# A change to a kernel

A Trainium2 kernel in raw Bass. Each change is traced through the code before it is run; then its result is given, and at the end why.

## The inputs

The reference program's inputs, by name, type and shape:

~~~text
L0_attn_hidden_states: float32 [32, 256, 128]
L0_attn_Wq: float32 [128, 128]
L0_attn_Wk: float32 [128, 128]
L0_attn_Wv: float32 [128, 128]
L0_attn_Wg: float32 [128, 128]
L0_attn_Wo: float32 [128, 128]
L0_attn_lepe_w: float32 [128, 1, 5]
L0_attn_lepe_b: float32 [128]
L0_ffn_W: float32 [128, 128]
L0_ffn_Wp: float32 [32, 128]
L0_ffn_bp: float32 [32]
L0_ffn_sim: float32 [32, 4]
L0_ffn_temp: float32 [1]
L0_ffn_Wd0: float32 [1, 128]
L0_ffn_Wu0: float32 [128, 1]
L0_ffn_Wd1: float32 [2, 128]
L0_ffn_Wu1: float32 [128, 2]
L0_ffn_Wd2: float32 [4, 128]
L0_ffn_Wu2: float32 [128, 4]
L0_ffn_Wd3: float32 [8, 128]
L0_ffn_Wu3: float32 [128, 8]
L1_attn_W: float32 [128, 384]
L1_attn_b: float32 [384]
L1_ffn_w_gate: float32 [16, 128]
L1_ffn_w1_e: float32 [16, 64, 128]
L1_ffn_w3_e: float32 [16, 64, 128]
L1_ffn_w2_e: float32 [16, 128, 64]
L1_ffn_w1_s: float32 [128, 128]
L1_ffn_w3_s: float32 [128, 128]
L1_ffn_w2_s: float32 [128, 128]
~~~

## The kernel

This version passes the check below. Parts that the changes do not touch are left out, as marked.

~~~python
from contextlib import ExitStack
import numpy as np
import concourse.bass as bass
from concourse import mybir
ALU = mybir.AluOpType
ACT = mybir.ActivationFunctionType
AX = mybir.AxisListType
F32 = mybir.dt.float32
F32R = mybir.dt.float32r
BF16 = mybir.dt.bfloat16
P = 128
SEQ = 256
TILES = 4
BLOCK = TILES * P
SEQS = BLOCK // SEQ
HEADS, HD = 8, 16
TAPS = 5
PROJ, RANKS = 32, (1, 2, 4, 8)
RANK_SUM, RANK_PAD = sum(RANKS), 16
SUB = 32
EXPERTS, GROUPS, EF = 16, 4, 64
CHUNKS = EXPERTS * EF // P
UNITS = P // EXPERTS
KV = P + HEADS
LOGITS = PROJ + len(RANKS)
ALLCH = CHUNKS + 1
EPS = 1e-5
CLAMP_MAX = float(np.log(1.0 / 0.01))
A_SCALE = HD ** -0.5
C_SCALE = P ** -0.5
MASKED = -9.0e15
WEIGHT_COLS = {}
CONST_COLS = {}
def _place(table, parts):
    at = 0
# ... lines 36 to 39 left out
N_WEIGHT = _place(WEIGHT_COLS, [("w1", ALLCH * P), ("w3", ALLCH * P), ("qk", 2 * P), ("g", P), ("v", P), ("base", P),
                                ("proj", PROJ), ("logit", len(RANKS)), ("down", RANK_PAD), ("cq", P), ("ck", P),
                                ("cv", P), ("gate", EXPERTS)])
W_LATE, W_SPLIT = WEIGHT_COLS["w3"][1], WEIGHT_COLS["v"][1]
W_SMALL = WEIGHT_COLS["down"][1] - WEIGHT_COLS["proj"][0]
N_CONST = _place(CONST_COLS, [("w2", ALLCH * P), ("sel_exp", CHUNKS * P), ("ident", P), ("wo", P), ("cos", BLOCK),
                              ("sin", BLOCK), ("hmask", P), ("hmask8", HEADS), ("taps", TAPS), ("tapb", 1),
                              ("bp", PROJ), ("bcq", 1), ("bck", 1), ("bcv", P), ("causal", P), ("order", len(RANKS)),
                              ("before", GROUPS * GROUPS), ("temp", 1), ("wp", P), ("sim", len(RANKS)),
                              ("bprep", P), ("ones", P), ("up", P), ("zero", TILES * EXPERTS),
# ... lines 50 to 55 stand in the diff
class Signal:
    def __init__(self, sem, per):
# ... lines 58 to 63 stand in the diff
    return not (isinstance(n, int) and n == 0)
def build(nc, x_dram, weight_dram, whole_dram, out_dram):
    blocks = x_dram.shape[0] // BLOCK
# ... lines 67 to 74 left out
    with ExitStack() as ctx:
        def sb(name, shape, dt=F32):
            return ctx.enter_context(nc.sbuf_tensor(name, shape, dt))
        def sig(name, per=1):
            return Signal(ctx.enter_context(nc.semaphore(name)), per)
        bank = [ctx.enter_context(nc.psum_tensor(f"bank{i}", [P, BLOCK], F32)) for i in range(8)]
        GB, UB, CB, YB = bank[0:4]
        A0, A1 = bank[4:6]
        B0, B1 = bank[6:8]
        w_raw = sb("w_raw", [P, N_WEIGHT])
        w_hi = sb("w_hi", [P, W_SPLIT], F32R)
        w_lo = sb("w_lo", [P, W_SPLIT], F32R)
        whole = sb("whole", [P, N_CONST])
        def hi(name, a=0, b=None):
            lo_, up_ = WEIGHT_COLS[name]
            return w_hi[:, lo_ + a:(up_ if b is None else lo_ + b)]
        def lo(name, a=0, b=None):
            lo_, up_ = WEIGHT_COLS[name]
            return w_lo[:, lo_ + a:(up_ if b is None else lo_ + b)]
        def by_unit(name):
            a, b = WEIGHT_COLS[name]
            return w_raw[:, a:a + CHUNKS * P].rearrange("p (e c r) -> p c e r", e=EXPERTS, r=UNITS)
        def routed(ap):
            return ap[:, 0:CHUNKS * P].rearrange("p (c e r) -> p c e r", e=EXPERTS, r=UNITS)
        def shared(name):
            a, b = WEIGHT_COLS[name]
            return w_raw[:, a + CHUNKS * P:b]
        def const(name, parts=P):
            a, b = CONST_COLS[name]
            return whole[0:parts, a:b]
        ident = const("ident")
        ident_b = sb("ident_b", [P, P], BF16)
        causal_b = sb("causal_b", [P, P], BF16)
        clamp_t = sb("clamp_t", [P, 1])
        escale = sb("escale", [P, 1])
        sim_sq = sb("sim_sq", [PROJ, 4])
        sim_n2 = sb("sim_n2", [PROJ, 4])
# ... lines 112 to 118 stand in the diff
        x0T_lo = sb("x0T_lo", [P, BLOCK], F32R)
        x3T_hi = [sb(f"x3T_hi{i}", [P, BLOCK], F32R) for i in range(2)]
        x3T_lo = [sb(f"x3T_lo{i}", [P, BLOCK], F32R) for i in range(2)]
# ... lines 122 to 125 left out
        v_one = sb("v_one", [P, TILES, KV])
# ... lines 127 to 132 left out
        vT = sb("vT", [P, SEQS, SEQ + 4])
        conv = sb("conv", [P, SEQS, SEQ])
# ... lines 135 to 146 left out
        proj_sq = sb("proj_sq", [P, TILES, PROJ])
# ... lines 148 to 154 stand in the diff
        lg_e = sb("lg_e", [P, TILES, 4])
        lg_sum = sb("lg_sum", [P, TILES])
        lw_max = sb("lw_max", [P, TILES])
        cand = sb("cand", [P, TILES, 4])
        cand_max = sb("cand_max", [P, TILES])
        first = sb("first", [P, TILES, 4])
# ... lines 161 to 171 stand in the diff
        row_sum = sb("row_sum", [P, TILES])
        row_inv = sb("row_inv", [P, TILES])
        probT = sb("probT", [P, SEQS, 3 * P])
# ... lines 175 to 200 left out
        comb = sb("comb", [P, TILES, P])
# ... lines 202 to 210 stand in the diff
        p_qk, p_v, p_g, p_kv = sig("p_qk", 2), sig("p_v"), sig("p_g"), sig("p_kv")
        p_qT, p_vT, p_num = sig("p_qT"), sig("p_vT"), sig("p_num", SEQS)
# ... lines 213 to 219 left out
        v_st = [sig(f"v_st{k}", TILES) for k in range(4)]
        g_ln = [sig(f"g_ln{k}", 10 if k == 0 else 11) for k in range(4)]
# ... lines 222 to 233 stand in the diff
        a_silu, v_gu, v_hid = sig("a_silu", ALLCH), sig("v_gu", ALLCH), sig("v_hid", CHUNKS)
        block = ctx.enter_context(nc.Block())
        @block.sync
        def _(sp):
            nc.sync.dma_start(whole[:, C_LATE:], whole_dram[:, C_LATE:]).then_inc(k_in.sem, 16)
# ... lines 239 to 244 stand in the diff
            for e in range(EXPERTS):
                rows, cols = e * EF % P, a + e * EF // P * P
# ... lines 247 to 266 left out
        def _(pe):
# ... lines 268 to 272 left out
            def tile(ap, t):
                return ap[:, t * P:(t + 1) * P]
            def transpose_tiles(out, src, eye, parts=P):
                for t in range(TILES):
                    last = nc.tensor.transpose(out[0:parts, t * P:(t + 1) * P], src(t), eye)
                return last
            def raw(name, a=0, b=None):
# ... lines 280 to 292 stand in the diff
                    pe.wait_ge(v_mix.sem, v_mix.at(n - 1))
# ... lines 294 to 299 stand in the diff
            def a_qk(n):
                for h, b in ((0, A0), (1, A1)):
# ... lines 302 to 310 left out
            def a_g_(n):
                pe.wait_ge(v_rope.sem, v_rope.at(n, 3))
                mm3(A0[:], hi("g"), lo("g"), x0T_hi[:], x0T_lo[:]).then_inc(p_g.sem, 1)
# ... lines 314 to 319 stand in the diff
                           start=i == 0, stop=i == 1)
                last.then_inc(p_kv.sem, 1)
# ... lines 322 to 338 left out
            def a_out(n):
                pe.wait_ge(g_oT.sem, g_oT.at(n))
                for t in range(TILES):
                    last = mm(tile(A1, t), tile(oT, t), const("wo"), start=True, stop=True)
                last.then_inc(p_y.sem, 1)
# ... lines 344 to 353 stand in the diff
                    last = mm(B0[:, t * w:(t + 1) * w], tile(xT[1], t), w_raw[:, a:b], start=True, stop=True)
# ... lines 355 to 395 stand in the diff
                    last.then_inc(p_pT.sem, 1)
            def c_av(n):
                pe.wait_ge(a_pT.sem, a_pT.at(n))
# ... lines 399 to 411 left out
            def d_cT(n):
# ... lines 413 to 415 left out
                transpose_tiles(CB, lambda t: comb[:, t], ident).then_inc(p_cT.sem, 1)
            def d_hidden(n, odd, c):
# ... lines 418 to 424 stand in the diff
                    pe.wait_ge(a_silu.sem, a_silu.at(n, c))
                w = c * P, (c + 1) * P
                mm3(GB[:], hi("w1", *w), lo("w1", *w), xh[:], xl[:]).then_inc(p_G.sem, 1)
# ... lines 428 to 430 left out
            def d_down(n, c):
# ... lines 432 to 435 left out
                if c == 0 and started(n):
# ... lines 437 to 447 stand in the diff
                if a: a_vT_(i)
                if d: d_hidden(i - 3, 1 - odd, 1)
                if c: c_pT(i - 2)
                if a: a_qk(i)
# ... lines 452 to 463 stand in the diff
                if a: a_num_(i)
# ... lines 465 to 471 left out
                if b: b_up(i - 1)
# ... lines 473 to 478 stand in the diff
                if b: c_xT(i - 1)
# ... lines 480 to 491 left out
        @block.scalar
# ... lines 493 to 514 stand in the diff
                    fn(x2[:, t, :], B1[:, t * P:(t + 1) * P], ACT.Identity, scale=rstd[1][:, t:t + 1],
                       bias=shift[1][:, t:t + 1]).then_inc(a_x2.sem, 1)
# ... lines 517 to 529 left out
            def a_vT_(n):
# ... lines 531 to 535 left out
                fn(neg_mean[:], v_sum[:], ACT.Copy, scale=-1.0 / SEQ).then_inc(a_mean.sem, 1)
                act.wait_ge(a_mean.sem, a_mean.at(n))
                for s in range(SEQS):
# ... lines 539 to 544 stand in the diff
                act.wait_ge(v_b.sem, v_b.at(n, B_LOGITS))
                fn(lg_e[:], lg_s[:], ACT.Exp).then_inc(a_b.sem, 1)
            def b_small(n):
                act.wait_ge(p_small.sem, p_small.at(n))
# ... lines 549 to 569 stand in the diff
                act.wait_ge(g_ln[2].sem, g_ln[2].at(n))
                for t in range(TILES):
                    fn(x3[odd][:, t, :], res[2][:, t, :], ACT.Identity, scale=rstd[2][:, t:t + 1],
                       bias=shift[2][:, t:t + 1]).then_inc(a_x3.sem, 1)
# ... lines 574 to 587 left out
            def d_silu(n, c):
# ... lines 589 to 591 left out
                fn(silu[:, c % 2], GB[:], ACT.Silu).then_inc(a_silu.sem, 1)
            def turn(i, odd):
# ... lines 594 to 599 stand in the diff
                if c: c_pT(i - 2)
                if d: d_silu(i - 3, 1)
                if b: copy_xT(i - 1, 1, B0)
                if b: b_small(i - 1)
# ... lines 604 to 612 stand in the diff
                if c: r_hi(i - 2, odd)
# ... lines 614 to 620 left out
# ... lines 621 to 626 stand in the diff
# ... lines 627 to 631 left out
        def _(dve):
            tt, ts, stt, red = (nc.vector.tensor_tensor, nc.vector.tensor_scalar, nc.vector.scalar_tensor_tensor,
# ... lines 634 to 668 stand in the diff
                return ap.rearrange("p (t d) -> p t d", t=TILES)
            def per_tile(ap, w=4):
                return ap.unsqueeze(2).broadcast_to([P, TILES, w])
            def all_tiles(ap, w=4):
                return ap.unsqueeze(1).broadcast_to([P, TILES, w])
# ... lines 674 to 712 left out
            def a_layer_norm(n):
                dve.wait_ge(g_ln[0].sem, g_ln[0].at(n))
                for t in range(TILES):
                    ts(x1[:, t, :], res[0][:, t, :], mean[0][:, t:t + 1], rstd[0][:, t:t + 1],
                       ALU.subtract, ALU.mult).then_inc(v_x1.sem, 1)
            def a_res(n, half):
# ... lines 719 to 761 stand in the diff
                       ret[:, :, e:e + 1].broadcast_to([P, TILES, k]), ALU.mult).then_inc(v_down.sem, 1)
                    at += k
                dve.wait_ge(v_down.sem, v_down.at(n, len(RANKS)))
# ... lines 765 to 806 left out
                    stt(groups(g_tie[:]), groups(g_diff[:]), 0.0, all_tiles(const("before"), GROUPS * GROUPS),
                        ALU.is_equal, ALU.mult).then_inc(v_r.sem, 1)
# ... lines 809 to 818 left out
            def b_res(n):
                dve.wait_ge(p_up.sem, p_up.at(n))
# ... lines 821 to 833 stand in the diff
                dve.wait_ge(v_rinv.sem, v_rinv.at(n))
                dve.wait_ge(p_av.sem, p_av.at(n))
# ... lines 836 to 887 left out
            def d_res(n, odd):
# ... lines 889 to 891 left out
                tt(res[3][:], x3[odd][:], tiles(YB[:]), ALU.add).then_inc(v_res[3].sem, 1)
# ... lines 893 to 898 stand in the diff
                if b: a_layer_norm(i - 1)
                if e: d_res(i - 4, odd)
# ... lines 901 to 914 stand in the diff
# ... lines 915 to 928 left out
# ... lines 929 to 934 stand in the diff
                if d: d_hid(i - 3, 7)
                if c: r_groups(i - 2, 4)
# ... lines 937 to 943 stand in the diff
# ... lines 944 to 947 left out
# ... lines 948 to 960 stand in the diff
                    tt(qk[:, 2 * h:2 * h + 2, :].rearrange("p t d -> p (t d)"), rope_c[:, h], rope_s[:, h],
                       ALU.add).then_inc(g_qk.sem, 1)
# ... lines 963 to 986 left out
            def b_norm(n):
                pool.wait_ge(v_b.sem, v_b.at(n, B_NORM2))
                tt(proj_rn[:], proj_n2c[:], const("neg_half"), ALU.pow).then_inc(g_b.sem, 1)
# ... lines 990 to 993 left out
            def x3_lo(n, odd):
                pool.wait_ge(a_xT[3].sem, a_xT[3].at(n))
                pool.wait_ge(a_x3h.sem, a_x3h.at(n))
                tt(x3T_lo[odd][:], xT[3][:], x3T_hi[odd][:].bitcast(F32), ALU.subtract).then_inc(g_x3l.sem, 1)
# ... lines 998 to 1003 stand in the diff
# ... lines 1004 to 1029 left out
    c["order"] = np.tile(np.arange(4, 0, -1), (P, 1))
    g = np.arange(GROUPS)
    c["before"] = np.tile((g[None, :] < g[:, None]).reshape(1, -1), (P, 1))
# ... lines 1033 to 1038 left out
        lo, up = CONST_COLS[name]
# ... lines 1040 to 1044 left out
        lo, up = table[name]
# ... lines 1046 to 1055 left out
    down = np.concatenate([moe("w2_e").transpose(0, 2, 1).reshape(EXPERTS * EF, P), moe("w2_s").T], axis=0)
    rows = lambda a: np.repeat(a.reshape(1, -1), P, axis=0)
    up = np.zeros((3, SUB, P), np.float32)
    up[:, 0:RANK_SUM] = np.concatenate([ffn(f"Wu{i}").T for i in range(4)], axis=0)
    up = up.reshape(3 * SUB, P)
# ... lines 1061 to 1066 left out
    whole = _constants()
# ... lines 1068 to 1086 left out
~~~

## The check

Each version is built for the chip and then run in the instruction-level simulator with its race detector on. The run must end, and the outputs must be finite and agree with the reference within bounds. A version can fail by a data race, a semaphore race, a deadlock, NaN or inf, wrong values, a read of memory that it has not written, or a refusal by the build. The simulator fills memory that was never written with NaN and refuses most reads of bytes that still belong to an earlier tile.

## Change 1, to the kernel above

~~~diff
--- before.py
+++ after.py
@@ -50,6 +50,10 @@
                               ("carry", TILES * EXPERTS), ("half", TILES), ("neg_half", TILES), ("quarter", TILES),
                               ("inv_p", TILES), ("eps", TILES)])
 C_LATE = CONST_COLS["sel_exp"][1]
+W_FFN = WEIGHT_COLS["base"][0], WEIGHT_COLS["down"][1]
+W_ATT = WEIGHT_COLS["cq"][0], WEIGHT_COLS["cv"][1]
+THIRD = 16
+HALF = 4 * THIRD
 LATE_LOADS = 2 + EXPERTS
 def n_is(n, least):
     return not isinstance(n, int) or n >= least
@@ -58,6 +62,8 @@
         self.sem, self.per = sem, per
     def at(self, n, k=None):
         return n * self.per + (self.per if k is None else k)
+def opening(i):
+    return isinstance(i, int) and i == 0
 def second(i):
     return isinstance(i, int) and i == 1
 def started(n):
@@ -112,7 +118,6 @@
         sim_rn = sb("sim_rn", [PROJ, 4])
         sim_s = sb("sim_s", [PROJ, 4])
         b_logit = sb("b_logit", [P, LOGITS])
-        bcq_s = sb("bcq_s", [P, 1])
         x_in = sb("x_in", [P, 2, TILES, P])
         xT = [sb(f"x{k}T", [P, BLOCK]) for k in range(4)]
         x0T_hi = sb("x0T_hi", [P, BLOCK], F32R)
@@ -148,7 +153,6 @@
         proj_n2 = sb("proj_n2", [P, TILES])
         proj_n2c = sb("proj_n2c", [P, TILES])
         proj_rn = sb("proj_rn", [P, TILES])
-        proj_b = sb("proj_b", [P, TILES, LOGITS])
         lg = sb("lg", [P, TILES, 4])
         lg_max = sb("lg_max", [P, TILES])
         lg_s = sb("lg_s", [P, TILES, 4])
@@ -161,11 +165,14 @@
         ret = sb("ret", [P, TILES, 4])
         small = sb("small", [P, TILES, W_SMALL])
         down_m = sb("down_m", [P, TILES, RANK_SUM])
-        down_x = sb("down_x", [P, TILES, 3, SUB])
-        downT = sb("downT", [3 * SUB, BLOCK], F32R)
-        up_x = sb("up_x", [3 * SUB, P], F32R)
+        down_x = sb("down_x", [P, TILES, 4, THIRD])
+        downT = sb("downT", [P, BLOCK // 2], F32R)
+        up_raw = sb("up_raw", [P, P])
+        up_h = sb("up_h", [P, P], F32R)
+        up_d = sb("up_d", [P, P])
+        up_x = sb("up_x", [P, P], F32R)
+        up_m = sb("up_m", [P, 3])
         cqT = sb("cqT", [P, BLOCK])
-        ckT = sb("ckT", [P, BLOCK])
         cv = sb("cv", [P, TILES, P])
         neg_max = sb("neg_max", [P, TILES])
         prob = sb("prob", [P, SEQS, 3 * P])
@@ -202,9 +209,17 @@
         silu = sb("silu", [P, 2, BLOCK])
         gu = sb("gu", [P, 2, BLOCK])
         hid = sb("hid", [P, 2, BLOCK])
+        centre = prob[:].rearrange("p s c -> p (s c)")[:, 0:3 * P]
+        pair_T = probT[:].rearrange("p s c -> p (s c)")[:, 0:2 * P]
         w_in, k_in, late_in, x_st = sig("w_in"), sig("k_in"), sig("late_in"), sig("x_st", 16)
         x_ld = [sig(f"x_ld{i}", 16) for i in range(2)]
-        setup_v, setup_a, setup_p, setup_g = sig("setup_v"), sig("setup_a"), sig("setup_p"), sig("setup_g")
+        up_in = sig("up_in", 6 * 16)
+        s_zero, s_small, s_norm, s_n2, s_pow = sig("s_zero", 4), sig("s_small", 5), sig("s_norm"), sig("s_n2"), sig("s_pow")
+        s_scale, s_sim, s_psim, s_logit = sig("s_scale"), sig("s_sim"), sig("s_psim"), sig("s_logit", 3)
+        s_high, s_low, s_late_h, s_late_l = sig("s_high"), sig("s_low"), sig("s_late_h", 4), sig("s_late_l", 4)
+        s_sum, s_ffn, s_bias, s_psum, s_att = sig("s_sum"), sig("s_ffn", 3), sig("s_bias", 3), sig("s_psum"), sig("s_att")
+        s_tr, s_wT, s_pair, s_pair_a = sig("s_tr"), sig("s_wT"), sig("s_pair"), sig("s_pair_a")
+        s_uph, s_up = sig("s_uph"), sig("s_up", 6)
         p_xT = [sig(f"p_x{k}T") for k in range(4)]
         a_xT = [sig(f"a_x{k}T") for k in range(4)]
         a_x0h, g_x0l, a_x3h, g_x3l = sig("a_x0h"), sig("g_x0l"), sig("a_x3h"), sig("g_x3l")
@@ -222,12 +237,12 @@
         v_x1, a_x2, a_x3 = sig("v_x1", TILES), sig("a_x2", TILES), sig("a_x3", TILES)
         a_x4 = sig("a_x4", TILES)
         p_small, p_dnT, p_up = sig("p_small"), sig("p_dnT"), sig("p_up")
-        B_NORM2, B_LOGITS = 4, 7
-        v_b, g_b, a_b, v_down, a_dnT = sig("v_b", 13), sig("g_b"), sig("a_b"), sig("v_down", len(RANKS) + 2), sig("a_dnT")
+        B_NORM2, B_LOGITS = 3, 6
+        v_b, g_b, a_b, v_down, a_dnT = sig("v_b", 12), sig("g_b"), sig("a_b"), sig("v_down", len(RANKS) + 2), sig("a_dnT")
         a_small = sig("a_small")
-        p_cq, p_ck, p_cv, p_s, p_pT, p_av = sig("p_cq"), sig("p_ck"), sig("p_cv"), sig("p_s", 2), sig("p_pT", 2), sig("p_av")
-        a_cq, a_ck, v_cv, v_max, a_exp, a_pT, v_rinv = (sig("a_cq"), sig("a_ck"), sig("v_cv"), sig("v_max", 4),
-                                                        sig("a_exp", 4), sig("a_pT", 2), sig("v_rinv"))
+        p_cq, p_cv, p_s, p_pT, p_av = sig("p_cq"), sig("p_cv"), sig("p_s", 2), sig("p_pT", 2), sig("p_av")
+        a_cq, a_cv, v_max, a_exp, a_pT, v_rinv = (sig("a_cq"), sig("a_cv"), sig("v_max", 4), sig("a_exp", 4),
+                                                  sig("a_pT", 2), sig("v_rinv"))
         R_MASKED, R_TOP = 13, 17
         p_gate, a_ez, v_r, p_cT = sig("p_gate"), sig("a_ez"), sig("v_r", 29), sig("p_cT")
         p_G, p_U, p_w2 = sig("p_G", ALLCH), sig("p_U", ALLCH), sig("p_w2", ALLCH)
@@ -239,6 +254,12 @@
             nc.sync.dma_start(x_in[:, 0], x_view[0]).then_inc(x_ld[0].sem, 16)
             nc.sync.dma_start(w_raw[:, W_LATE:], weight_dram[:, W_LATE:]).then_inc(w_in.sem, 16)
             nc.sync.dma_start(x_in[:, 1], x_view[1]).then_inc(x_ld[1].sem, 16)
+            a, b = CONST_COLS["up"]
+            sp.wait_ge(s_zero.sem, s_zero.at(0))
+            for u in range(2):
+                for part in range(3):
+                    at = u * HALF + part * THIRD
+                    nc.sync.dma_start(up_raw[at:at + THIRD], whole_dram[part * SUB:part * SUB + THIRD, a:b]).then_inc(up_in.sem, 16)
             nc.sync.dma_start(w_raw[:, 0:W_LATE], weight_dram[:, 0:W_LATE]).then_inc(late_in.sem, 16)
             a, b = CONST_COLS["w2"]
             nc.sync.dma_start(whole[:, a + CHUNKS * P:b], whole_dram[:, a + CHUNKS * P:b]).then_inc(late_in.sem, 16)
@@ -280,13 +301,26 @@
                 first, end = WEIGHT_COLS[name]
                 return w_raw[:, first + a:(end if b is None else first + b)]
             pe.wait_ge(k_in.sem, 16)
-            pe.wait_ge(setup_v.sem, 1)
-            mm(A0[0:PROJ, 0:4], const("ones", PROJ)[:, 0:PROJ], sim_sq[:], start=True, stop=True).then_inc(setup_p.sem, 1)
-            pe.wait_ge(setup_v.sem, 7)
-            mm(A1[:, 0:4], const("wp", PROJ), sim_s[:], start=True, stop=True)
-            mm(B0[:, 0:4], const("bprep", PROJ), sim_s[:], start=True, stop=True).then_inc(setup_p.sem, 1)
-            pe.wait_ge(setup_v.sem, 13)
-            pe.wait_ge(setup_a.sem, 4)
+            def s_norm_():
+                pe.wait_ge(s_small.sem, s_small.at(0))
+                mm(YB[0:PROJ, 0:4], const("ones", PROJ)[:, 0:PROJ], sim_sq[:], start=True, stop=True).then_inc(s_norm.sem, 1)
+            def s_logit_():
+                pe.wait_ge(s_sim.sem, s_sim.at(0))
+                mm(UB[:, 0:4], const("wp", PROJ), sim_s[:], start=True, stop=True)
+                mm(UB[:, 4:8], const("bprep", PROJ), sim_s[:], start=True, stop=True).then_inc(s_psim.sem, 1)
+            def s_ffn_():
+                pe.wait_ge(s_logit.sem, s_logit.at(0))
+                mm(GB[:, 0:W_FFN[1] - W_FFN[0]], const("ones"), w_raw[:, slice(*W_FFN)], start=True, stop=True).then_inc(s_sum.sem, 1)
+            def s_att_():
+                pe.wait_ge(s_bias.sem, s_bias.at(0))
+                mm(CB[:, 0:3 * P], const("ones"), centre, start=True, stop=True).then_inc(s_psum.sem, 1)
+            def s_turn():
+                pe.wait_ge(s_att.sem, s_att.at(0))
+                nc.tensor.transpose(YB[:, 0:P], raw("cq"), ident)
+                nc.tensor.transpose(YB[:, P:2 * P], raw("ck"), ident).then_inc(s_tr.sem, 1)
+            def s_pair_():
+                pe.wait_ge(s_wT.sem, s_wT.at(0))
+                mm(CB[:, 0:P], pair_T[:, 0:P], pair_T[:, P:2 * P], start=True, stop=True).then_inc(s_pair.sem, 1)
             def a_xT_(n, half, load):
                 pe.wait_ge(x_ld[half].sem, x_ld[half].at(load))
                 if started(n):
@@ -294,6 +328,8 @@
                 transpose_tiles(A0, lambda t: x_in[:, half, t], ident).then_inc(p_xT[0].sem, 1)
             def a_vT_(n):
                 pe.wait_ge(g_x0l.sem, g_x0l.at(n))
+                if not started(n):
+                    pe.wait_ge(s_low.sem, s_low.at(0))
                 if started(n):
                     pe.wait_ge(v_res[0].sem, v_res[0].at(n - 1))
                 mm3(A1[:], hi("v"), lo("v"), x0T_hi[:], x0T_lo[:]).then_inc(p_vT.sem, 1)
@@ -314,6 +350,8 @@
             def a_kv(n):
                 pe.wait_ge(g_qk.sem, g_qk.at(n))
                 pe.wait_ge(a_v.sem, a_v.at(n))
+                if not started(n):
+                    pe.wait_ge(s_zero.sem, s_zero.at(0, 2))
                 for s in range(SEQS):
                     for i in range(2):
                         last = mm(A1[:, s * SEQ:s * SEQ + KV], qk[:, 2 * s + i, P:2 * P], v_one[:, 2 * s + i, :],
@@ -344,10 +382,12 @@
             def b_xT(n):
                 pe.wait_ge(v_x1.sem, v_x1.at(n))
                 if started(n):
-                    pe.wait_ge(a_pT.sem, a_pT.at(n - 1, 1))
+                    pe.wait_ge(a_pT.sem, a_pT.at(n - 1))
                 transpose_tiles(B0, lambda t: x1[:, t], ident).then_inc(p_xT[1].sem, 1)
             def b_small(n):
                 pe.wait_ge(a_xT[1].sem, a_xT[1].at(n))
+                if not started(n):
+                    pe.wait_ge(s_ffn.sem, s_ffn.at(0))
                 a, b = WEIGHT_COLS["proj"][0], WEIGHT_COLS["down"][1]
                 w = b - a
                 for t in range(TILES):
@@ -355,41 +395,48 @@
                 last.then_inc(p_small.sem, 1)
             def b_dnT(n):
                 pe.wait_ge(v_down.sem, v_down.at(n))
-                transpose_tiles(B0, lambda t: down_x[:, t].rearrange("p a r -> p (a r)"), ident, parts=3 * SUB).then_inc(p_dnT.sem, 1)
+                for i in range(2):
+                    last = nc.tensor.transpose(tile(B0, i), down_x[:, 2 * i:2 * i + 2].rearrange("p t a r -> p (t a r)"), ident)
+                last.then_inc(p_dnT.sem, 1)
             def b_up(n):
                 pe.wait_ge(a_dnT.sem, a_dnT.at(n))
                 if started(n):
                     pe.wait_ge(a_ez.sem, a_ez.at(n - 1))
-                for t in range(TILES):
+                else:
+                    pe.wait_ge(s_up.sem, s_up.at(0))
+                for t in range(TILES):
+                    rows = slice(t % 2 * HALF, t % 2 * HALF + 3 * THIRD)
                     mm(tile(B1, t), tile(xT[1], t), raw("base"), start=True, stop=False)
-                    last = mm(tile(B1, t), tile(downT, t), up_x[:], start=False, stop=True)
+                    last = mm(tile(B1, t), tile(downT[rows], t // 2), up_x[rows], start=False, stop=True)
                 last.then_inc(p_up.sem, 1)
             def c_xT(n):
                 pe.wait_ge(a_x2.sem, a_x2.at(n))
                 transpose_tiles(B0, lambda t: x2[:, t], ident).then_inc(p_xT[2].sem, 1)
             def c_project(n):
                 pe.wait_ge(a_xT[2].sem, a_xT[2].at(n))
+                if not started(n):
+                    pe.wait_ge(s_pair_a.sem, s_pair_a.at(0))
                 mm(B1[:], raw("cq"), xT[2][:], start=True, stop=True).then_inc(p_cq.sem, 1)
-                mm(B0[:], raw("ck"), xT[2][:], start=True, stop=True).then_inc(p_ck.sem, 1)
             def c_value(n):
-                pe.wait_ge(a_cq.sem, a_cq.at(n))
-                for t in range(TILES):
-                    last = mm(tile(B1, t), tile(xT[2], t), raw("cv"), start=True, stop=True)
+                for t in range(TILES):
+                    last = mm(tile(B0, t), tile(xT[2], t), raw("cv"), start=True, stop=True)
                 last.then_inc(p_cv.sem, 1)
             def c_scores(n):
-                pe.wait_ge(a_ck.sem, a_ck.at(n))
-                for s, b in ((0, B0), (1, B1)):
+                if not started(n):
+                    pe.wait_ge(s_small.sem, s_small.at(0))
+                pe.wait_ge(a_cq.sem, a_cq.at(n))
+                for s, b in ((0, B1), (1, B0)):
                     if s == 1:
-                        pe.wait_ge(v_cv.sem, v_cv.at(n))
+                        pe.wait_ge(a_cv.sem, a_cv.at(n))
                     q0, q1 = tile(cqT, 2 * s), tile(cqT, 2 * s + 1)
-                    k0, k1 = tile(ckT, 2 * s), tile(ckT, 2 * s + 1)
-                    mm(b[:, 0:P], ident_b[:], causal_b[:], start=True, stop=False)
-                    mm(b[:, 0:P], q0, k0, start=False, stop=True)
-                    mm(b[:, P:2 * P], q1, k0, start=True, stop=True)
-                    mm(b[:, 2 * P:3 * P], ident_b[:], causal_b[:], start=True, stop=False)
+                    k0, k1 = tile(xT[2], 2 * s), tile(xT[2], 2 * s + 1)
+                    diagonal = b[:].rearrange("p (i w) -> p i w", w=2 * P)[:, :, 0:P]
+                    mm(diagonal, ident_b[:], causal_b[:].unsqueeze(1).broadcast_to([P, 2, P]), start=True, stop=False)
+                    mm(b[:, 0:P], q0, k0, start=False, stop=False)
+                    mm(b[:, P:2 * P], q1, k0, start=False, stop=False)
                     mm(b[:, 2 * P:3 * P], q1, k1, start=False, stop=True).then_inc(p_s.sem, 1)
             def c_pT(n):
-                for s, b in ((0, B0), (1, B1)):
+                for s, b in ((0, B1), (1, B0)):
                     pe.wait_ge(a_exp.sem, a_exp.at(n, 2 * s + 2))
                     for i in range(3):
                         last = nc.tensor.transpose(b[:, i * P:(i + 1) * P], prob[:, s, i * P:(i + 1) * P], ident)
@@ -418,7 +465,7 @@
                 xh, xl = x3T_hi[odd], x3T_lo[odd]
                 if c == 0 and not started(n):
                     pe.wait_ge(late_in.sem, LATE_LOADS * 16)
-                    pe.wait_ge(setup_v.sem, 13 + 4)
+                    pe.wait_ge(s_late_l.sem, s_late_l.at(0))
                 if c == 0:
                     pe.wait_ge(g_x3l.sem, g_x3l.at(n))
                 if c > 0 or started(n):
@@ -437,11 +484,14 @@
                     pe.wait_ge(v_res[3].sem, v_res[3].at(n - 1))
                 a = CONST_COLS["w2"][0] + c * P
                 for t in range(TILES):
-                    last = mm(tile(YB, t), tile(hid[:, c % 2], t), whole[:, a:a + P], start=c == 0 and t == 0, stop=c == CHUNKS and t == TILES - 1)
+                    last = mm(tile(YB, t), tile(hid[:, c % 2], t), whole[:, a:a + P],
+                              start=c == 0 and t == 0, stop=c == CHUNKS and t == TILES - 1)
                 last.then_inc(p_w2.sem, 1)
             def turn(i, odd, load=None):
                 a, b, c, d, e = live(i), live(i - 1), live(i - 2), live(i - 3), live(i - 4)
                 if a: a_xT_(i, odd, load)
+                if opening(i): s_norm_()
+                if opening(i): s_logit_()
                 if d: d_hidden(i - 3, 1 - odd, 0)
                 if d: d_cT(i - 3)
                 if c: c_scores(i - 2)
@@ -452,12 +502,15 @@
                 if c: c_av(i - 2)
                 if b: b_xT(i - 1)
                 if a: a_g_(i)
+                if opening(i): s_ffn_()
+                if opening(i): s_att_()
                 if d: d_down(i - 3, 0)
                 if b: b_small(i - 1)
                 if a: a_v_(i)
                 if d: d_hidden(i - 3, 1 - odd, 2)
                 if a: a_kv(i)
                 if a: a_qT_(i)
+                if opening(i): s_turn()
                 if d: d_hidden(i - 3, 1 - odd, 3)
                 if d: d_down(i - 3, 1)
                 if d: d_hidden(i - 3, 1 - odd, 4)
@@ -473,6 +526,7 @@
                 if d: d_hidden(i - 3, 1 - odd, 6)
                 if d: d_down(i - 3, 5)
                 if a: a_aT(i)
+                if opening(i): s_pair_()
                 if d: d_hidden(i - 3, 1 - odd, 7)
                 if d: d_down(i - 3, 6)
                 if d: d_hidden(i - 3, 1 - odd, 8)
@@ -493,22 +547,30 @@
         def _(act):
             fn = nc.scalar.activation
             act.wait_ge(k_in.sem, 16)
-            act.wait_ge(setup_v.sem, 2)
-            fn(escale[:], clamp_t[:], ACT.Exp).then_inc(setup_a.sem, 1)
-            fn(bcq_s[:], const("bcq"), ACT.Copy, scale=C_SCALE).then_inc(setup_a.sem, 1)
-            fn(up_x[:], const("up", 3 * SUB), ACT.Copy).then_inc(setup_a.sem, 1)
-            act.wait_ge(w_in.sem, 16)
-            fn(w_hi[:, W_LATE:], w_raw[:, W_LATE:W_SPLIT], ACT.Copy).then_inc(setup_a.sem, 1)
-            act.wait_ge(setup_a.sem, 4)
-            act.wait_ge(setup_v.sem, 13)
+            act.wait_ge(s_small.sem, s_small.at(0, 2))
+            fn(escale[:], clamp_t[:], ACT.Exp).then_inc(s_scale.sem, 1)
+            def split():
+                act.wait_ge(w_in.sem, 16)
+                fn(w_hi[:, W_LATE:], w_raw[:, W_LATE:W_SPLIT], ACT.Copy).then_inc(s_high.sem, 1)
+            def s_up_():
+                act.wait_ge(up_in.sem, up_in.at(0))
+                act.wait_ge(s_zero.sem, s_zero.at(0))
+                fn(up_h[:], up_raw[:], ACT.Copy).then_inc(s_uph.sem, 1)
+            def s_turn():
+                act.wait_ge(s_tr.sem, s_tr.at(0))
+                fn(pair_T, YB[:, 0:2 * P], ACT.Copy).then_inc(s_wT.sem, 1)
+            def s_pair_():
+                act.wait_ge(s_pair.sem, s_pair.at(0))
+                a, b = WEIGHT_COLS["cq"]
+                fn(w_raw[:, a:b], CB[:, 0:P], ACT.Copy, scale=C_SCALE).then_inc(s_pair_a.sem, 1)
             def split_late():
                 act.wait_ge(late_in.sem, LATE_LOADS * 16)
                 for name in ("w1", "w3"):
-                    fn(routed(hi(name)), by_unit(name), ACT.Copy).then_inc(setup_a.sem, 1)
-                    fn(hi(name, CHUNKS * P), shared(name), ACT.Copy).then_inc(setup_a.sem, 1)
+                    fn(routed(hi(name)), by_unit(name), ACT.Copy).then_inc(s_late_h.sem, 1)
+                    fn(hi(name, CHUNKS * P), shared(name), ACT.Copy).then_inc(s_late_h.sem, 1)
             def copy_xT(n, k, b):
                 act.wait_ge(p_xT[k].sem, p_xT[k].at(n))
-                fn(xT[k][:], b[:], ACT.Copy).then_inc(a_xT[k].sem, 1)
+                fn(xT[k][:], b[:], ACT.Identity, bias=const("ones")[:, 0:1]).then_inc(a_xT[k].sem, 1)
             def b_layer_norm(n):
                 act.wait_ge(g_ln[1].sem, g_ln[1].at(n))
                 for t in range(TILES):
@@ -539,6 +601,8 @@
                     fn(v_cent[:, s * SEQ:(s + 1) * SEQ], vT[:, s, 2:2 + SEQ], ACT.Identity,
                        bias=neg_mean[:, s:s + 1]).then_inc(a_cent.sem, 1)
             def a_tap0(n):
+                if not started(n):
+                    act.wait_ge(s_zero.sem, s_zero.at(0))
                 fn(conv[:], vT[:, :, 0:SEQ], ACT.Identity, scale=const("taps")[:, 0:1],
                    bias=const("tapb")).then_inc(a_tap.sem, 1)
             def b_exp(n):
@@ -549,21 +613,22 @@
                 fn(small[:].rearrange("p t c -> p (t c)"), B0[:, 0:TILES * W_SMALL], ACT.Copy).then_inc(a_small.sem, 1)
             def b_dnT(n):
                 act.wait_ge(p_dnT.sem, p_dnT.at(n))
-                fn(downT[:], B0[0:3 * SUB, :], ACT.Copy).then_inc(a_dnT.sem, 1)
+                fn(downT[:], B0[:, 0:2 * P], ACT.Copy).then_inc(a_dnT.sem, 1)
             def c_qkv(n):
                 act.wait_ge(p_cq.sem, p_cq.at(n))
-                fn(cqT[:], B1[:], ACT.Identity, scale=C_SCALE, bias=bcq_s[:]).then_inc(a_cq.sem, 1)
-                act.wait_ge(p_ck.sem, p_ck.at(n))
-                fn(ckT[:], B0[:], ACT.Identity, bias=const("bck")).then_inc(a_ck.sem, 1)
+                fn(cqT[:], B1[:], ACT.Copy).then_inc(a_cq.sem, 1)
+            def c_value(n):
+                act.wait_ge(p_cv.sem, p_cv.at(n))
+                fn(cv[:].rearrange("p t d -> p (t d)"), B0[:], ACT.Copy).then_inc(a_cv.sem, 1)
             def c_exp(n):
-                for s, b in ((0, B0), (1, B1)):
+                for s, b in ((0, B1), (1, B0)):
                     act.wait_ge(v_max.sem, v_max.at(n, 2 * s + 2))
                     for i, (a, w) in enumerate(((0, P), (P, 2 * P))):
                         t = 2 * s + i
                         fn(prob[:, s, a:a + w], b[:, a:a + w], ACT.Exp, bias=neg_max[:, t:t + 1],
                            accum_out=row_sum[:, t:t + 1]).then_inc(a_exp.sem, 1)
             def c_pT(n):
-                for s, b in ((0, B0), (1, B1)):
+                for s, b in ((0, B1), (1, B0)):
                     act.wait_ge(p_pT.sem, p_pT.at(n, s + 1))
                     fn(probT[:, s, :], b[:, 0:3 * P], ACT.Copy).then_inc(a_pT.sem, 1)
             def c_norm(n, odd):
@@ -594,6 +659,7 @@
                 a, b, c, d, e = live(i), live(i - 1), live(i - 2), live(i - 3), live(i - 4)
                 if d: d_silu(i - 3, 0)
                 if a: x0_hi(i)
+                if opening(i): split()
                 if second(i): split_late()
                 if c: c_exp(i - 2)
                 if a: a_vT_(i)
@@ -604,9 +670,12 @@
                 if a: a_g_(i)
                 if a: a_v_(i)
                 if a: a_tap0(i)
+                if opening(i): s_turn()
+                if opening(i): s_up_()
                 if d: d_silu(i - 3, 2)
                 if a: a_qT_(i)
                 if d: d_silu(i - 3, 3)
+                if opening(i): s_pair_()
                 if b: b_exp(i - 1)
                 if c: c_norm(i - 2, odd)
                 if d: d_silu(i - 3, 4)
@@ -621,6 +690,7 @@
                 if d: d_silu(i - 3, 8)
                 if b: copy_xT(i - 1, 2, B0)
                 if b: c_qkv(i - 1)
+                if b: c_value(i - 1)
             for i in range(LEAD):
                 turn(i, i % 2)
             with act.Fori(0, loops) as k:
@@ -634,35 +704,69 @@
                                 nc.vector.tensor_reduce)
             dve.wait_ge(k_in.sem, 16)
             sim = const("sim", PROJ)
-            tt(sim_sq[:], sim, sim, ALU.mult).then_inc(setup_v.sem, 1)
-            ts(clamp_t[:], const("temp"), CLAMP_MAX, None, ALU.min).then_inc(setup_v.sem, 1)
-            nc.vector.tensor_copy(ident_b[:], ident).then_inc(setup_v.sem, 1)
-            nc.vector.tensor_copy(causal_b[:], const("causal")).then_inc(setup_v.sem, 1)
-            dve.wait_ge(setup_p.sem, 1)
-            ts(sim_n2[:], A0[0:PROJ, 0:4], 1e-24, None, ALU.max).then_inc(setup_v.sem, 1)
-            nc.vector.memset(down_x[:], 0.0).then_inc(setup_v.sem, 1)
-            dve.wait_ge(setup_g.sem, 2)
-            dve.wait_ge(setup_a.sem, 1)
-            stt(sim_s[:], sim, escale[0:PROJ, 0:1], sim_rn[:], ALU.mult, ALU.mult).then_inc(setup_v.sem, 1)
-            dve.wait_ge(w_in.sem, 16)
-            dve.wait_ge(setup_a.sem, 4)
-            tt(w_lo[:, W_LATE:], w_raw[:, W_LATE:W_SPLIT], w_hi[:, W_LATE:].bitcast(F32), ALU.subtract).then_inc(setup_v.sem, 1)
-            dve.wait_ge(setup_p.sem, 2)
-            a, b = WEIGHT_COLS["logit"]
-            nc.vector.tensor_copy(w_raw[:, a:b], A1[:, 0:4]).then_inc(setup_v.sem, 1)
-            nc.vector.tensor_copy(b_logit[:, PROJ:LOGITS], B0[:, 0:4]).then_inc(setup_v.sem, 1)
-            nc.vector.tensor_copy(b_logit[:, 0:PROJ], const("bp")).then_inc(setup_v.sem, 1)
-            tt(up_x[SUB:2 * SUB], const("up")[SUB:2 * SUB], up_x[SUB:2 * SUB].bitcast(F32), ALU.subtract).then_inc(setup_v.sem, 1)
-            a, b = WEIGHT_COLS["base"]
-            tt(w_raw[:, a:b], w_raw[:, a:b], ident, ALU.add).then_inc(setup_v.sem, 1)
-            dve.wait_ge(setup_g.sem, 2 + 3)
-            dve.wait_ge(setup_v.sem, 13)
+            tt(sim_sq[:], sim, sim, ALU.mult).then_inc(s_small.sem, 1)
+            ts(clamp_t[:], const("temp"), CLAMP_MAX, None, ALU.min).then_inc(s_small.sem, 1)
+            nc.vector.tensor_copy(ident_b[:], ident).then_inc(s_small.sem, 1)
+            nc.vector.tensor_copy(causal_b[:], const("causal")).then_inc(s_small.sem, 1)
+            nc.vector.memset(down_x[:], 0.0).then_inc(s_small.sem, 1)
+            def w_cols(a, b):
+                return w_raw[:, a:b]
+            def split():
+                dve.wait_ge(w_in.sem, 16)
+                dve.wait_ge(s_high.sem, s_high.at(0))
+                tt(w_lo[:, W_LATE:], w_raw[:, W_LATE:W_SPLIT], w_hi[:, W_LATE:].bitcast(F32), ALU.subtract).then_inc(s_low.sem, 1)
+            def s_norm_():
+                dve.wait_ge(s_norm.sem, s_norm.at(0))
+                ts(sim_n2[:], YB[0:PROJ, 0:4], 1e-24, None, ALU.max).then_inc(s_n2.sem, 1)
+            def s_sim_():
+                dve.wait_ge(s_pow.sem, s_pow.at(0))
+                dve.wait_ge(s_scale.sem, s_scale.at(0))
+                stt(sim_s[:], sim, escale[0:PROJ, 0:1], sim_rn[:], ALU.mult, ALU.mult).then_inc(s_sim.sem, 1)
+            def s_logit_():
+                dve.wait_ge(s_psim.sem, s_psim.at(0))
+                dve.wait_ge(w_in.sem, 16)
+                nc.vector.tensor_copy(w_cols(*WEIGHT_COLS["logit"]), UB[:, 0:4]).then_inc(s_logit.sem, 1)
+                nc.vector.tensor_copy(b_logit[:, PROJ:LOGITS], UB[:, 4:8]).then_inc(s_logit.sem, 1)
+                nc.vector.tensor_copy(b_logit[:, 0:PROJ], const("bp")).then_inc(s_logit.sem, 1)
+            def s_ffn_():
+                dve.wait_ge(s_sum.sem, s_sum.at(0))
+                dve.wait_ge(s_logit.sem, s_logit.at(0))
+                w = w_cols(*W_FFN)
+                stt(w, GB[:, 0:W_FFN[1] - W_FFN[0]], -1.0 / P, w, ALU.mult, ALU.add).then_inc(s_ffn.sem, 1)
+                dve.wait_ge(s_ffn.sem, s_ffn.at(0, 1))
+                w = w_cols(WEIGHT_COLS["proj"][0], WEIGHT_COLS["logit"][1])
+                stt(w, b_logit[:], 1.0 / P, w, ALU.mult, ALU.add).then_inc(s_ffn.sem, 1)
+                w = w_cols(*WEIGHT_COLS["base"])
+                tt(w, w, ident, ALU.add).then_inc(s_ffn.sem, 1)
+            def s_bias_():
+                dve.wait_ge(w_in.sem, 16)
+                for i, (name, bias) in enumerate((("cq", "bcq"), ("ck", "bck"))):
+                    stt(centre[:, i * P:(i + 1) * P], ident, const(bias), w_cols(*WEIGHT_COLS[name]), ALU.mult, ALU.subtract).then_inc(s_bias.sem, 1)
+                stt(centre[:, 2 * P:3 * P], const("bcv"), 1.0 / P, w_cols(*WEIGHT_COLS["cv"]), ALU.mult, ALU.subtract).then_inc(s_bias.sem, 1)
+            def s_att_():
+                dve.wait_ge(s_psum.sem, s_psum.at(0))
+                w = w_cols(*W_ATT)
+                stt(w, CB[:, 0:3 * P], 1.0 / P, w, ALU.mult, ALU.add).then_inc(s_att.sem, 1)
+            def s_up_():
+                up = lambda k: dve.wait_ge(s_up.sem, s_up.at(0, k))
+                m8 = const("hmask8")
+                tt(up_m[:, 0:1], m8[:, 1:2], m8[:, 5:6], ALU.add).then_inc(s_up.sem, 1)
+                up(1)
+                ts(up_m[:, 1:2], up_m[:, 0:1], 1.0 / A_SCALE, None, ALU.mult).then_inc(s_up.sem, 1)
+                up(2)
+                ts(up_m[:, 2:3], up_m[:, 1:2], -1.0, 1.0, ALU.mult, ALU.add).then_inc(s_up.sem, 1)
+                dve.wait_ge(s_uph.sem, s_uph.at(0))
+                tt(up_d[:], up_raw[:], up_h[:].bitcast(F32), ALU.subtract).then_inc(s_up.sem, 1)
+                up(4)
+                ts(up_d[:], up_d[:], up_m[:, 1:2], None, ALU.mult).then_inc(s_up.sem, 1)
+                up(5)
+                stt(up_x[:], up_h[:].bitcast(F32), up_m[:, 2:3], up_d[:], ALU.mult, ALU.add).then_inc(s_up.sem, 1)
             def split_late():
                 dve.wait_ge(late_in.sem, LATE_LOADS * 16)
-                dve.wait_ge(setup_a.sem, 4 + 4)
+                dve.wait_ge(s_late_h.sem, s_late_h.at(0))
                 for name in ("w1", "w3"):
-                    tt(routed(lo(name)), by_unit(name), routed(hi(name).bitcast(F32)), ALU.subtract).then_inc(setup_v.sem, 1)
-                    tt(lo(name, CHUNKS * P), shared(name), hi(name, CHUNKS * P).bitcast(F32), ALU.subtract).then_inc(setup_v.sem, 1)
+                    tt(routed(lo(name)), by_unit(name), routed(hi(name).bitcast(F32)), ALU.subtract).then_inc(s_late_l.sem, 1)
+                    tt(lo(name, CHUNKS * P), shared(name), hi(name, CHUNKS * P).bitcast(F32), ALU.subtract).then_inc(s_late_l.sem, 1)
             def heads(ap):
                 return ap.rearrange("p (h d) -> p h d", d=HD)
             def tiles(ap):
@@ -719,43 +823,41 @@
                 dve.wait_ge(p_y.sem, p_y.at(n))
                 tt(res[0][:], x_in[:, half], tiles(A1[:]), ALU.add).then_inc(v_res[0].sem, 1)
                 norm_stats(0, n)
-            def b_norm(n, part):
+            def b_norm(n):
                 bb = lambda k: dve.wait_ge(v_b.sem, v_b.at(n, k))
-                if part == 0:
-                    dve.wait_ge(a_small.sem, a_small.at(n))
-                    tt(proj_b[:], small[:, :, 0:LOGITS], all_tiles(b_logit[:], LOGITS), ALU.add).then_inc(v_b.sem, 1)
-                if part == 1:
-                    bb(1)
-                    tt(proj_sq[:], proj_b[:, :, 0:PROJ], proj_b[:, :, 0:PROJ], ALU.mult).then_inc(v_b.sem, 1)
-                    bb(2)
-                    red(proj_n2[:], proj_sq[:], AX.X, ALU.add).then_inc(v_b.sem, 1)
-                    bb(3)
-                    ts(proj_n2c[:], proj_n2[:], 1e-24, None, ALU.max).then_inc(v_b.sem, 1)
+                dve.wait_ge(a_small.sem, a_small.at(n))
+                tt(proj_sq[:], small[:, :, 0:PROJ], small[:, :, 0:PROJ], ALU.mult).then_inc(v_b.sem, 1)
+                bb(1)
+                red(proj_n2[:], proj_sq[:], AX.X, ALU.add).then_inc(v_b.sem, 1)
+                bb(2)
+                ts(proj_n2c[:], proj_n2[:], 1e-24, None, ALU.max).then_inc(v_b.sem, 1)
             def b_logits(n):
                 bb = lambda k: dve.wait_ge(v_b.sem, v_b.at(n, k))
                 dve.wait_ge(g_b.sem, g_b.at(n))
-                tt(lg[:], proj_b[:, :, PROJ:LOGITS], per_tile(proj_rn[:]), ALU.mult).then_inc(v_b.sem, 1)
+                tt(lg[:], small[:, :, PROJ:LOGITS], per_tile(proj_rn[:]), ALU.mult).then_inc(v_b.sem, 1)
+                bb(4)
+                red(lg_max[:], lg[:], AX.X, ALU.max).then_inc(v_b.sem, 1)
                 bb(5)
-                red(lg_max[:], lg[:], AX.X, ALU.max).then_inc(v_b.sem, 1)
-                bb(6)
                 tt(lg_s[:], lg[:], per_tile(lg_max[:]), ALU.subtract).then_inc(v_b.sem, 1)
             def b_first(n):
                 bb = lambda k: dve.wait_ge(v_b.sem, v_b.at(n, k))
+                bb(6)
+                stt(cand[:], lg_s[:], 0.0, all_tiles(const("order")), ALU.is_equal, ALU.mult).then_inc(v_b.sem, 1)
                 bb(7)
-                stt(cand[:], lg_s[:], 0.0, all_tiles(const("order")), ALU.is_equal, ALU.mult).then_inc(v_b.sem, 1)
+                red(cand_max[:], cand[:], AX.X, ALU.max).then_inc(v_b.sem, 1)
                 bb(8)
-                red(cand_max[:], cand[:], AX.X, ALU.max).then_inc(v_b.sem, 1)
-                bb(9)
                 tt(first[:], cand[:], per_tile(cand_max[:]), ALU.is_equal).then_inc(v_b.sem, 1)
             def b_weigh(n):
                 bb = lambda k: dve.wait_ge(v_b.sem, v_b.at(n, k))
+                if not started(n):
+                    dve.wait_ge(s_small.sem, s_small.at(0))
                 dve.wait_ge(a_b.sem, a_b.at(n))
                 red(lg_sum[:], lg_e[:], AX.X, ALU.add).then_inc(v_b.sem, 1)
+                bb(10)
+                nc.vector.reciprocal(lw_max[:], lg_sum[:]).then_inc(v_b.sem, 1)
                 bb(11)
-                nc.vector.reciprocal(lw_max[:], lg_sum[:]).then_inc(v_b.sem, 1)
+                tt(ret[:], first[:], per_tile(lw_max[:]), ALU.mult).then_inc(v_b.sem, 1)
                 bb(12)
-                tt(ret[:], first[:], per_tile(lw_max[:]), ALU.mult).then_inc(v_b.sem, 1)
-                bb(13)
                 at = 0
                 for e, k in enumerate(RANKS):
                     tt(down_m[:, :, at:at + k], small[:, :, PROJ + 4 + at:PROJ + 4 + at + k],
@@ -821,13 +923,10 @@
                 for t in range(TILES):
                     nc.vector.bn_stats(stats[1][:, t, :], B1[:, t * P:(t + 1) * P]).then_inc(v_st[1].sem, 1)
             def c_max(n):
-                for s, b in ((0, B0), (1, B1)):
+                for s, b in ((0, B1), (1, B0)):
                     dve.wait_ge(p_s.sem, p_s.at(n, s + 1))
                     for i, (a, w) in enumerate(((0, P), (P, 2 * P))):
                         red(neg_max[:, 2 * s + i:2 * s + i + 1], b[:, a:a + w], AX.X, ALU.max, negate=True).then_inc(v_max.sem, 1)
-            def c_value(n):
-                dve.wait_ge(p_cv.sem, p_cv.at(n))
-                tt(cv[:], tiles(B1[:]), const("bcv").unsqueeze(1).broadcast_to([P, TILES, P]), ALU.add).then_inc(v_cv.sem, 1)
             def c_res(n):
                 dve.wait_ge(a_exp.sem, a_exp.at(n))
                 nc.vector.reciprocal(row_inv[:], row_sum[:]).then_inc(v_rinv.sem, 1)
@@ -893,6 +992,11 @@
                 norm_stats(3, n)
             def turn(i, odd):
                 a, b, c, d, e = live(i), live(i - 1), live(i - 2), live(i - 3), live(i - 4)
+                if opening(i): s_norm_()
+                if opening(i): s_sim_()
+                if opening(i): split()
+                if opening(i): s_logit_()
+                if opening(i): s_bias_()
                 if d: d_gu(i - 3, 0)
                 if c: c_max(i - 2)
                 if d: d_hid(i - 3, 0)
@@ -901,14 +1005,15 @@
                 if a: a_rope(i)
                 if c: c_res(i - 2)
                 if d: d_gu(i - 3, 1)
-                if b: b_norm(i - 1, 0)
                 if d: d_hid(i - 3, 1)
                 if d: d_gu(i - 3, 2)
-                if b: b_norm(i - 1, 1)
+                if b: b_norm(i - 1)
                 if d: d_hid(i - 3, 2)
                 if d: d_gu(i - 3, 3)
                 if b: b_logits(i - 1)
+                if opening(i): s_att_()
                 if a: a_kv(i)
+                if opening(i): s_ffn_()
                 if d: d_hid(i - 3, 3)
                 if b: b_first(i - 1)
                 if b: b_weigh(i - 1)
@@ -929,6 +1034,7 @@
                 if c: r_groups(i - 2, 2)
                 if d: d_hid(i - 3, 6)
                 if a: a_mix(i)
+                if opening(i): s_up_()
                 if second(i): split_late()
                 if c: r_groups(i - 2, 3)
                 if d: d_gu(i - 3, 7)
@@ -937,7 +1043,6 @@
                 if d: d_gu(i - 3, 8)
                 if a: a_res(i, odd)
                 if c: r_combine(i - 2)
-                if b: c_value(i - 1)
             for i in range(LEAD):
                 turn(i, i % 2)
             with dve.Fori(0, loops) as k:
@@ -948,13 +1053,14 @@
         @block.gpsimd
         def _(pool):
             tt = nc.gpsimd.tensor_tensor
+            nc.gpsimd.memset(up_raw[:], 0.0).then_inc(s_zero.sem, 1)
+            nc.gpsimd.memset(v_one[:, :, P:KV], 1.0).then_inc(s_zero.sem, 1)
+            nc.gpsimd.memset(vT[:, :, 0:2], 0.0).then_inc(s_zero.sem, 1)
+            nc.gpsimd.memset(vT[:, :, SEQ + 2:SEQ + 4], 0.0).then_inc(s_zero.sem, 1)
             pool.wait_ge(k_in.sem, 16)
-            nc.gpsimd.memset(v_one[:, :, P:KV], 1.0).then_inc(setup_g.sem, 1)
-            pool.wait_ge(setup_v.sem, 5)
-            tt(sim_rn[:], sim_n2[:], const("neg_half", PROJ), ALU.pow).then_inc(setup_g.sem, 1)
-            nc.gpsimd.memset(vT[:, :, 0:2], 0.0).then_inc(setup_g.sem, 1)
-            nc.gpsimd.memset(vT[:, :, SEQ + 2:SEQ + 4], 0.0).then_inc(setup_g.sem, 1)
-            nc.gpsimd.memset(conv[:], 0.0).then_inc(setup_g.sem, 1)
+            def s_pow_():
+                pool.wait_ge(s_n2.sem, s_n2.at(0))
+                tt(sim_rn[:], sim_n2[:], const("neg_half", PROJ), ALU.pow).then_inc(s_pow.sem, 1)
             def a_rope(n):
                 for h in range(2):
                     pool.wait_ge(v_rope.sem, v_rope.at(n, 3 * h + 3))
@@ -998,6 +1104,7 @@
             def turn(i, odd):
                 a, b, c, d, e = live(i), live(i - 1), live(i - 2), live(i - 3), live(i - 4)
                 if a: x0_lo(i)
+                if opening(i): s_pow_()
                 if a: a_rope(i)
                 if c: ln_of(2, i - 2)
                 if b: b_norm(i - 1)
~~~

### Trace

1. The diff in order.
- Constants and helpers: `W_FFN`, `W_ATT`, `THIRD`, `HALF`, `opening`.
- Buffers: `bcq_s`, `proj_b` and `ckT` go. `down_x` becomes [P,4,4,16] and `downT` [P,256]. `up_raw/up_h/up_d/up_m` and the aliases `centre` (in `prob`) and `pair_T` (in `probT`) arrive, and `up_x` becomes [P,P].
- Semaphores: `setup_*` is split into `s_*`; `v_b` goes 13→12; `a_cv` replaces `v_cv`; `p_ck`/`a_ck` go.
- SP: six DMAs into `up_raw`.
- PE: setup moves into turn 0 on YB, UB, GB, CB. `b_dnT`, `b_up`, `c_*` change and B0/B1 swap.
- ACT: `copy_xT` adds a bias of ones; `split`, `s_turn`, `s_up_`, `s_pair_`, `c_value` are new.
- DVE: weight centring, `s_up_`, renumbered `b_*`; `c_value` goes.
- Pool: memsets move first, the `conv` memset goes, `s_pow_` is new.

2. Does `bias=const("ones")[:, 0:1]` corrupt `xT[1]`? x1 is `(res-mean)*rstd`, so its channel sum is zero. `s_ffn_` turns W into W − colsum/P, whose column sums are 0. Then (x+1)·W' = x·W. Adding `b_logit/P` on 128 rows makes 1·W' the bias, which replaces the removed `proj_b` addition. `down` gets no bias. `base` then gets ident: (x+1)·(W'+I) = xW + x + 1. The extra constant 1 per row is removed by the next layer norm, whose statistics read B1.

3. `xT[2]`: `centre` holds diag(bcq) − cq, diag(bck) − ck and bcv/P − cv. Ones times that gives bias − colsum, and `stt(w, CB..., 1.0/P, w, mult, add)` yields column sums equal to the bias. Width is 384 fp32, within one bank. Values agree.

4. Pair product: `YB` receives cq^T and ck^T. `mm(CB, pair_T[:,0:P], pair_T[:,P:2P])` = cq·ck^T, scaled once by C_SCALE into the cq columns. `mm(B1, raw("cq"), xT[2])` gives (x cq ck^T)^T, and the score with `xT[2]` as moving operand is x cq ck^T x^T. Orientation is right.

5. Is `copy_xT` also used for k=0 or k=3, where gate and expert weights are not centred? The printed calls are k=1 and k=2 only. The bodies of `x0_hi` and `r_hi` are left out, so this stays an open risk with no printed fault.

6. Turn 0 by hand for deadlock. Pool does four memsets (`s_zero`=4). SP has issued x_in and w_raw before waiting for 4. PE `a_xT_` → ACT `x0_hi` → Pool `x0_lo` → `s_pow_`. PE `s_norm_` waits `s_small` 5; DVE gives `s_n2`; Pool gives `s_pow`; with `s_scale`, DVE gives `s_sim`; PE gives `s_psim`. DVE `split` needs `s_high`, which ACT gives after `x0_hi`. PE `a_vT_` waits `s_low`, which does not need `a_vT_`. DVE `s_bias_` comes before rope. PE `s_ffn_` and `s_att_` follow `a_g_`, which needs `v_rope` from the earlier `a_rope`. DVE `s_att_` needs `s_psum`, issued before PE `a_kv`. PE `s_turn` follows. No cycle.

7. ACT `s_pair_` waits for PE after `a_aT`. Could `a_aT` need a later ACT instruction? The later printed ACT calls are for b, c and d. Lines 614–620 are left out; seven b, c, d calls, among them `d_silu` 5, 6 and 7, could fill them, but this is not shown.

8. Setup bank reuse. YB: DVE reads it into `sim_n2` before `s_att`, which PE waits for before `s_turn`. CB: DVE's read precedes `s_att` and ACT's read precedes `s_pair_a`, awaited in `c_project`. GB and UB are covered by `s_ffn` at 3 in `b_small(0)`. YB's ACT read is covered by `s_wT`. The d stage starts at turn 3. `prob` and `probT` are first rewritten at turn 2, after `p_s`/`p_pT` from PE, whose matmuls complete in program order.

9. c stage banks. `c_project` waits `a_xT[2]`, so B0 is read out and B1 was released through `a_x2`. `c_value` then writes B0, legal for the same reason. `c_scores` on B1 waits `a_cq`, on B0 waits `a_cv`. `b_xT` now waits both `a_pT` increments because B0 is drained second. `cv` is rewritten only after `p_cv(n+1)`, which PE issues after `c_av(n)`.

10. Accumulation: `diagonal` covers columns 0–127 and 256–383 with start=True. The Trainium skill's PSUM page says the first matmul clears the bits of the whole bank and sets those of the columns it writes, so q0k0 and q1k1 add to the mask. In columns 128–255 the bit is clear, so start=False overwrites. Correct.

11. `down_x` transposes: 2 tiles × 64 = 128 rows, and B0 uses 256 columns. `b_up` reads rows 0–47 or 64–111 of both operands at matching starts. Are row tiles 0 and 64 in flight together into B1? The tensor engine tiling and PSUM material warns that different row tiles may collide in one bank. Between them stands a K=128 `base` matmul that occupies all rows, so they are never neighbours.

12. `up_x`: parts lie at 0, 16, 32 and 64, 80, 96. The mask adds head columns 1 and 5, rows 16–31 and 80–95 if `hmask8` holds A_SCALE at its head's rows (definition left out); times 4 gives 1. The mix keeps high parts elsewhere and the difference there. Gap rows are zeroed before the DMAs by `s_zero` 4. `s_up` steps 1, 2, 4, 5 are awaited before use, and PE waits 6. `up_in` is waited for in full at 96.

13. `v_b`: norm 1–3, logits 4–6, first 7–9, weigh 10–12. Waits bb(4), bb(5), bb(6), bb(7), bb(8), bb(10), bb(11), bb(12) match, as do `B_NORM2`=3 and `B_LOGITS`=6. `small` now feeds `lg` directly and lives until `v_down`, before the next PE `b_dnT` and `b_small`.

14. Removed waits. `ident_b`/`causal_b`: `c_scores` waits `s_small` 5. `v_one`: `a_kv` waits `s_zero` 2. `vT` pads: `a_tap0` waits 4, and it writes all of `conv`, so that memset is not needed. The `down_x` memset: `b_weigh` waits. Late splits: `s_late_h` 4 and `s_late_l` 4. Gate columns in `w_raw` are covered through `s_logit`, whose DVE side waited for `w_in`. SBUF shrinks overall.

15. Weighing. No printed line fails. The riskiest new access is the +1 in `copy_xT`, closed for k=1 and 2 by the centring in `s_ffn_` and `s_att_`; the residual risk is the unseen k=0/3 path, which would give wrong values. The forecast is a pass.

Verdict before the run: it passes the check (chance of passing: 72 in 100).

### Result

The version failed with a data race.

~~~text
PsumBankConflict: PSUM bank conflict (core 0): PE WRITE(bank7) and the earlier PE WRITE(bank7) both use PSUM bank 7, partitions 0-31, and nothing orders them: the earlier instruction is PE instruction #104 and engine PE is only synchronized with PE instructions through #102. PSUM collision: two Tensor Engine matmuls from different row tiles (stationary operands at SBUF partitions 0 and 64, tiling mode 64x128) write the same PSUM bank quadrant (partitions 0-127 and 0-127) without ordering. The PE array runs different row tiles of one tiling mode concurrently; on trn2 this is NRT error 1004 (PSUM_COLLISION) at 4 or more fp32 columns per matmul and silently wrong sums at 1-2 columns.
Prior Instruction I-297 :  PE Matmult out=[dt.float32@bank7_set:[[512, 128], [1, 128]]] in=[dt.float32r@up_x_set:[[128, 48], [1, 128]], dt.float32r@downT_set:[[256, 48], [1, 128]]] start_tensor_calc=False stop_tensor_calc=True tile_size=(64, 128) tile_position=(0, 0) 
Current Instruction I-299 :  PE Matmult out=[dt.float32@bank7_set+128:[[512, 128], [1, 128]]] in=[dt.float32r@up_x_set+8192:[[128, 48], [1, 128]], dt.float32r@downT_set+16384:[[256, 48], [1, 128]]] start_tensor_calc=False stop_tensor_calc=True tile_size=(64, 128) tile_position=(64, 0) 
~~~

## Trying a fix

The message names two PE writes to bank7, which is `B1`: I-297 (#104) at `tile_position=(0, 0)` and I-299 at (64, 0). In `b_up` these are the `up_x[rows]` matmuls of tiles 0 and 1, set off by the new `rows = slice(t % 2 * HALF, ...)`. PE is synchronized only through #102. Step 11 saw the two row tiles, but wrongly took the `base` matmul between them for ordering; the race detector takes neither queue order nor an instruction of another tiling mode as ordering them. Tiles 2 and 3 repeat the slip. A repair can make PE wait for completion when the row tile of these products changes. Running tiles 0 and 2, then 1 and 3, leaves one change per call and keeps the stacked layout. The other printed short matmuls, `s_norm_` and `s_logit_`, start at partition 0.

~~~diff
--- before.py
+++ after.py
@@ -237,5 +237,5 @@
         v_x1, a_x2, a_x3 = sig("v_x1", TILES), sig("a_x2", TILES), sig("a_x3", TILES)
         a_x4 = sig("a_x4", TILES)
-        p_small, p_dnT, p_up = sig("p_small"), sig("p_dnT"), sig("p_up")
+        p_small, p_dnT, p_up = sig("p_small"), sig("p_dnT"), sig("p_up", 2)
         B_NORM2, B_LOGITS = 3, 6
         v_b, g_b, a_b, v_down, a_dnT = sig("v_b", 12), sig("g_b"), sig("a_b"), sig("v_down", len(RANKS) + 2), sig("a_dnT")
@@ -405,9 +405,12 @@
                 else:
                     pe.wait_ge(s_up.sem, s_up.at(0))
-                for t in range(TILES):
+                for t in (0, 2, 1, 3):
+                    if t == 1:
+                        pe.wait_ge(p_up.sem, p_up.at(n, 1))
                     rows = slice(t % 2 * HALF, t % 2 * HALF + 3 * THIRD)
                     mm(tile(B1, t), tile(xT[1], t), raw("base"), start=True, stop=False)
                     last = mm(tile(B1, t), tile(downT[rows], t // 2), up_x[rows], start=False, stop=True)
-                last.then_inc(p_up.sem, 1)
+                    if t >= 2:
+                        last.then_inc(p_up.sem, 1)
             def c_xT(n):
                 pe.wait_ge(a_x2.sem, a_x2.at(n))
~~~

The increment on tile 2 completes after both row-tile-0 products, and PE waits for it before tile 1, so each change of row tile is ordered. Each `base` still directly precedes its own product, so accumulation holds. `p_up` now counts two per call; the printed DVE wait `p_up.at(n)` follows it, and left-out waits likely do too. No semaphore is added. The main risk is a second fault in the large change, such as the assumed `hmask8` values or a left-out use. Chance of passing: 77 in 100.

The patched version passed the check.

The pass confirms that the wait on `p_up.at(n, 1)` orders the two row tiles, and that the doubled count in `p_up` leaves the run ending; the patched version was not run on a chip. The patch cures the fault and keeps the stacked layout. The wait stands before both of tile 1's matmuls. The order on the way back, from tile 3 to the next call's tile 0, comes from the waits between calls.

## Why change 1 failed

The rule is in the message and in the Trainium skill's PSUM page: different row tiles may not access one PSUM bank at the same time, and software must order them. Disjoint columns do not help, because the conflict goes by bank and quadrant.

Before the change, `tile(downT, t)` and `up_x[:]` spanned `3 * SUB` = 96 rows from partition 0, so there was one row tile.

Chip harm is unclear. The skill reports error 1004 for racing row tiles, but also that matmuls complete in program order. Whether a full-array matmul between them suffices was not run.

The trace in hindsight. Step 11 went wrong. It found the exact pair of row ranges and then closed it with "Between them stands a K=128 `base` matmul that occupies all rows, so they are never neighbours."

No printed rule says that an intervening full-array matmul orders two row tiles. The PSUM page leaves the ordering to software, and the failing `b_up` has no wait or increment between its tiles: the only `then_inc` is on `last` after the loop. That was visible before the run.

Step 15 carried the error on with "No printed line fails": the row-tile products in `b_up` are printed. The pass of the patched version shows no second fault behind this one.

To carry over. When matmul operands are re-packed so that matmuls of one tiling mode start at different row tiles, check that their outputs share no quadrant of a PSUM bank or are ordered by a wait or an explicit drain; disjoint columns, or a full-array matmul in between, do not satisfy the check.
